# A change to a kernel

A Trainium2 kernel in raw Bass. Each change is traced through the code before it is run; then its result is given, and at the end why.

## The inputs

The reference program's inputs, by name, type and shape:

~~~text
x: float32 [3125, 128]
src: int32 [100000]
dst: int32 [100000]
edge_type_4: int32 [100000]
edge_weight: float32 [100000]
L0_gnn_W1w: float32 [128, 128]
L0_gnn_W1b: float32 [128]
L0_gnn_U1w: float32 [128, 128]
L0_gnn_U1b: float32 [128]
L0_gnn_W2w: float32 [128, 128]
L0_gnn_W2b: float32 [128]
L0_gnn_U2w: float32 [128, 128]
L0_gnn_U2b: float32 [128]
L0_gnn_W3w: float32 [128, 128]
L0_gnn_W3b: float32 [128]
L0_gnn_U3w: float32 [128, 128]
L0_gnn_U3b: float32 [128]
L0_gnn_bn_g: float32 [128]
L0_gnn_bn_b: float32 [128]
L0_gnn_m_w0: float32 [128, 128]
L0_gnn_m_b0: float32 [128]
L0_gnn_m_bng: float32 [128]
L0_gnn_m_bnb: float32 [128]
L0_gnn_m_w1: float32 [128, 128]
L0_gnn_m_b1: float32 [128]
L1_gnn_W: float32 [4, 128, 128]
L1_gnn_attn_src: float32 [4, 4, 32]
L1_gnn_attn_dst: float32 [4, 4, 32]
L1_gnn_bias: float32 [128]
L1_gnn_ln_gamma: float32 [128]
L1_gnn_ln_beta: float32 [128]
L2_gnn_q_w: float32 [128, 128]
L2_gnn_q_b: float32 [128]
L2_gnn_k_w: float32 [128, 128]
L2_gnn_v_w: float32 [128, 128]
L2_gnn_out_w: float32 [128, 128]
L2_gnn_out_b: float32 [128]
L2_gnn_g1: float32 [128]
L2_gnn_b1: float32 [128]
L2_gnn_lin1_w: float32 [512, 128]
L2_gnn_lin1_b: float32 [512]
L2_gnn_lin2_w: float32 [128, 512]
L2_gnn_lin2_b: float32 [128]
L2_gnn_g2: float32 [128]
L2_gnn_b2: float32 [128]
L3_gnn_Wm: float32 [257, 128]
L3_gnn_bm: float32 [128]
L3_gnn_W1: float32 [256, 128]
L3_gnn_b1: float32 [128]
L3_gnn_W2: float32 [128, 128]
L3_gnn_b2: float32 [128]
~~~

## The kernel

This version passes the check below. Parts that the changes do not touch are left out, as marked.

~~~python
from contextlib import ExitStack, contextmanager
import concourse.bass as bass
from concourse import mybir
F32 = mybir.dt.float32
F16 = mybir.dt.float16
BF16 = mybir.dt.bfloat16
I32 = mybir.dt.int32
ALU = mybir.AluOpType
ACT = mybir.ActivationFunctionType
AX = mybir.AxisListType
P = 128
N, D, E = 3125, 128, 100000
NB = -(-N // P)
# ... lines 14 to 17 left out
TURNS = 28
# ... lines 19 to 22 left out
RING = 4
# ... lines 24 to 27 left out
SIZES = [3, 2, 3, 2]
PER_HALF = len(SIZES)
# ... lines 30 to 33 left out
HOTS = 4
# ... lines 35 to 41 left out
BATCH = FOUND * P
# ... lines 43 to 69 left out
ROWS = ["L0_gnn_m_b1", "L1_gnn_bias", "L1_gnn_ln_gamma", "L1_gnn_ln_beta", "L2_gnn_q_b", "L3_gnn_bm", "L3_gnn_b2"]
# ... lines 71 to 74 left out
def hold(eng, sem, value):
    eng.wait_ge(sem, value)
    eng.nop(nofuse=True)
# ... lines 78 to 80 left out
    def sem(name):
        sems.append(nc.alloc_semaphore(f"{of}_{name}"))
        return sems[-1]
# ... lines 84 to 88 left out
def allocate(nc, ctx):
# ... lines 90 to 113 left out
    m.ones = sb("ones", [P, P])
# ... lines 115 to 125 left out
    m.arena = sb("arena", [P, ARENA])
    m.psum = ctx.enter_context(nc.psum_tensor("psum", [P, 8, 512], F32))
# ... lines 128 to 138 left out
    m.keys2 = dram("keys2", [T // HALF, NB * P], F16)
# ... lines 140 to 144 left out
        self.m, self.at = m, 0
# ... lines 146 to 160 left out
def setup_phase(nc, m, I):
    with phase(nc, "setup_phase") as sem:
# ... lines 163 to 201 left out
        hot_made = [sem(f"hot_made{h}") for h in range(2)]
# ... lines 203 to 217 left out
        with nc.Block() as block:
            @block.gpsimd
            def _(eng):
# ... lines 221 to 224 left out
                eng.memset(m.ones[:, :], 1.0).then_inc(const, 1)
# ... lines 226 to 259 left out
            def _(eng):
# ... lines 261 to 265 left out
                with eng.Fori(0, TURNS) as i:
                    eng.dma_start(lanes(m.seg_rows)[:, bass.ds(i * BODY, BODY), :].rearrange("p t f -> p (t f)"), zeros).then_inc(zeroed, 16)
# ... lines 268 to 281 left out
            def _(eng):
# ... lines 283 to 296 left out
                eng.activation(src_c, m.src[:, 0:T], ACT.Identity, bias=centre).then_inc(srcf_made, 1)
# ... lines 298 to 310 left out
                for r, name in enumerate(ROWS):
                    eng.dma_start(m.rows[:, r, :], I[name].partition_broadcast(P)).then_inc(l_small, 16)
# ... lines 313 to 315 left out
                eng.dma_start(m.edge_w[:, :], I["L3_gnn_Wm"][2 * D, :].partition_broadcast(P)).then_inc(l_small, 16)
                eng.wait_ge(l_small, 16 * SMALL)
            @block.tensor
            def _(eng):
# ... lines 320 to 322 left out
                for h in range(2):
                    eng.nop().then_inc(hot_free[h], 1)
                with eng.Fori(0, TURNS) as i:
                    for h in range(2):
                        eng.wait_ge(hot_made[h], 2 * i + 2)
# ... lines 328 to 339 left out
                eng.matmul(ps[:, 6, 64:64 + NB], m.ones[:, :], deg, start=True, stop=True).then_inc(cum_done, 1)
# ... lines 341 to 361 left out
            def _(eng):
# ... lines 363 to 381 left out
                with eng.Fori(0, TURNS) as i:
                    for h in range(2):
                        eng.wait_ge(hot_free[h], i + 1)
                        eng.tensor_tensor(hot_lo[h], spread(iota[:, 0:LOW], 1, [P, HALF, LOW]),
                                          spread(lo[:, bass.ds(i * BODY + h * HALF, HALF)], 2, [P, HALF, LOW]), ALU.is_equal).then_inc(hot_made[h], 1)
                        eng.tensor_tensor(hot_hi[h], spread(iota[:, 0:HIGH], 1, [P, HALF, HIGH]),
                                          spread(hi[:, bass.ds(i * BODY + h * HALF, HALF)], 2, [P, HALF, HIGH]), ALU.is_equal).then_inc(hot_made[h], 1)
# ... lines 389 to 446 left out
def grouped(g):
    first = (g // PER_HALF) * HALF + sum(SIZES[:g % PER_HALF]) + g % PER_HALF
# ... lines 449 to 453 left out
def layer0_edges(nc, m, I):
    with phase(nc, "layer0_edges") as sem:
# ... lines 456 to 460 left out
        keys = [A(HALF, P, dt=F16) for _ in range(2)]
# ... lines 462 to 464 left out
        hot = [A(N + 1, dt=BF16)[:, 0:N] for _ in range(HOTS)]
# ... lines 466 to 475 left out
        first = sem("lane_first_row")
        landed = [sem(f"x_rows_landed{h}") for h in range(2)]
        keys_in = [sem(f"keys_landed{h}") for h in range(2)]
# ... lines 479 to 485 left out
        hot_made, hot_by_scalar = sem("one_hots_made"), sem("one_hots_by_scalar")
        apart = sem("distances_made")
# ... lines 488 to 498 left out
        with nc.Block() as block:
            @block.sync
            def _(eng):
                def load(h, t):
                    eng.dma_start(xr[h], lanes(m.seg_rows)[:, t, :]).then_inc(landed[h], 16)
                def load_keys(h, t):
                    eng.dma_start(keys[h], m.src_lanes[t, :].rearrange("t l -> (t l)").partition_broadcast(P)).then_inc(keys_in[h], 16)
# ... lines 506 to 528 left out
            def _(eng):
                eng.indirect_dma_start(out=xr[1][:, HALF - 1, :], out_offset=None, in_=I["x"],
                                       in_offset=bass.IndirectOffsetOnAxis(ap=m.lane_first[:, 0:1], axis=0)).then_inc(first, 16)
# ... lines 532 to 534 left out
                with eng.Fori(0, TURNS) as i:
                    for g in range(GROUPS):
                        eng.wait_ge(kept, i * GROUPS + g + 2)
                        eng.wait_ge(ranked, (i * GROUPS + g + 1) * 2 + 1)
                        for k in range(len(grouped(g))):
# ... lines 540 to 542 left out
                            eng.nop(nofuse=True).then_inc(passed, 1)
# ... lines 544 to 548 left out
            def _(eng):
# ... lines 550 to 558 left out
                eng.engine_nop().then_inc(hot_made, 1)
                eng.wait_ge(first, 16)
# ... lines 561 to 578 left out
                def one_hot(i, n):
# ... lines 580 to 583 left out
                    eng.tensor_scalar(hot[n % HOTS], m.node_ids, of[:, CENTRED, s:s + 1], None, ALU.is_equal).then_inc(hot_made, 1)
                def group(i, g, started):
# ... lines 586 to 594 left out
                    eng.wait_ge(keys_in[h], 16 * i + 16)
# ... lines 596 to 609 left out
                def turn(i, started):
# ... lines 611 to 619 left out
                    eng.tensor_copy(keeps, m.keep[:, bass.ds(i * BODY, BODY)]).then_inc(staged, 1)
                    eng.tensor_copy(marks[:, SRC, :], m.src[:, bass.ds(i * BODY, BODY)]).then_inc(staged, 1)
# ... lines 622 to 630 left out
                last = TURNS - 1
# ... lines 632 to 638 left out
            def _(eng):
# ... lines 640 to 642 left out
                eng.nop().then_inc(summed, DEEP)
                eng.nop().then_inc(put, PLACED)
                eng.wait_ge(order_set, 1 + DEEP)
                def place(i, n):
# ... lines 647 to 649 left out
                    else:
                        eng.wait_ge(hot_made, turn_of * len(BY_VECTOR) + BY_VECTOR.index(k) + 2)
# ... lines 652 to 673 left out
            def _(eng):
                eng.nop().then_inc(weighed, 1)
                eng.nop().then_inc(kept, 1)
# ... lines 677 to 686 left out
                def one_hot(i, n):
# ... lines 688 to 690 left out
                    eng.activation(hot[n % HOTS], m.node_ids, ACT.Abs, bias=marks[:, CENTRED, s:s + 1], scale=-1.0).then_inc(apart, 1)
                    eng.wait_ge(apart, i * len(BY_SCALAR) + BY_SCALAR.index(n) + 1)
                    eng.activation(hot[n % HOTS], hot[n % HOTS], ACT.Relu, bias=m.ones[:, 0:1], scale=-1.0).then_inc(hot_by_scalar, 1)
                def turn(i, started):
                    eng.wait_ge(weighed, i * BODY + 1)
                    eng.activation(vals, m.val[:, bass.ds(i * BODY, BODY)], ACT.Copy).then_inc(vals_staged, 1)
                    eng.wait_ge(vals_staged, i + 1)
                    for g in range(GROUPS):
                        h, q = g // PER_HALF, g // 2
                        eng.wait_ge(summed, i * GROUPS + g + 1)
                        for k, s in enumerate(grouped(g)):
                            eng.wait_ge(carried, i * BODY + s + 2)
                            eng.activation(xv[g % DEEP][:, k, 0:D], xr[h][:, s % HALF, :], ACT.Copy, scale=vals[:, s:s + 1]).then_inc(weighed, 1)
# ... lines 704 to 707 left out
                        eng.activation(xp[q][:, g % 2, :], xr[h][:, s % HALF, :], ACT.Copy, scale=vals[:, s:s + 1]).then_inc(weighed, 1)
# ... lines 709 to 724 left out
    def __init__(self, eng, sem, start=0):
        self.eng, self.sem, self.n = eng, sem, start
# ... lines 727 to 741 left out
def layer0_nodes(nc, m, I):
    with phase(nc, "layer0_nodes") as sem:
# ... lines 744 to 749 left out
        bias = A(3)
        st_b = A(len(REALCH), 6)
        mv_b = A(2)
        sd_b, scale, shift = A(1), A(1), A(1)
# ... lines 754 to 794 left out
        with nc.Block() as block:
            @block.sync
            def _(eng):
                for k, name in enumerate(("L1_gnn_attn_src", "L1_gnn_attn_dst")):
                    eng.dma_start(attn[:, k, :], I[name].rearrange("r h d -> (r h d)").partition_broadcast(P)).then_inc(attn_in, 16)
# ... lines 800 to 884 left out
            def _(eng):
# ... lines 886 to 889 left out
                def gates(k):
                    at, n = CHUNKS[k]
                    eng.wait_ge(u_sum, k + 1)
                    eng.activation(uT[:, at:at + n], ps[:, u_bank(k), 0:n], ACT.Relu, bias=bias[:, 0:1]).then_inc(u_made, 1)
                    eng.wait_ge(r_sum, k + 1)
                    eng.activation(rT[:, at:at + n], ps[:, k, 0:n], ACT.Relu, bias=bias[:, 1:2]).then_inc(r_made, 1)
                eng.wait_ge(vec, 3)
                in_turns((turned_sum, gates))
                for k, (at, n) in enumerate(CHUNKS):
                    eng.wait_ge(f_sum, k + 1)
                    eng.activation(fT[:, at:at + n], ps[:, f_bank(k), 0:n], ACT.Tanh, bias=bias[:, 2:3]).then_inc(f_made, 1)
                eng.wait_ge(var1, 1)
                eng.activation(sd_b, mv_b[:, 1:2], ACT.Sqrt, bias=m.eps[:, 0:1]).then_inc(root1, 1)
                eng.wait_ge(scale1, 1)
                for k, (at, n) in enumerate(CHUNKS):
                    eng.activation(hT[:, at:at + n], oT[:, at:at + n], ACT.Relu, bias=shift, scale=scale).then_inc(h_made, 1)
                for k, (at, n) in enumerate(CHUNKS):
                    eng.wait_ge(g_sum, k + 1)
                    eng.activation(gT[:, at:at + n], ps[:, k % 2, 0:n], ACT.Identity, bias=c("L0_gnn_m_b0")).then_inc(g_made, 1)
                eng.wait_ge(var2, 1)
                eng.activation(sd_b, mv_b[:, 1:2], ACT.Sqrt, bias=m.eps[:, 0:1]).then_inc(root2, 1)
                eng.wait_ge(scale2, 1)
                for k, (at, n) in enumerate(CHUNKS):
                    eng.activation(h2T[:, at:at + n], gT[:, at:at + n], ACT.Relu, bias=shift, scale=scale).then_inc(h2_made, 1)
                def root(k):
                    b0, b1 = blocks(k)
                    eng.wait_ge(varn, k + 1)
                    eng.activation(sd_n[:, b0:b1], mv_n[:, b0:b1, 1], ACT.Sqrt, bias=m.eps[:, 0:1]).then_inc(rootn, 1)
# ... lines 918 to 1004 left out
        self.before = before
# ... lines 1006 to 1019 left out
    return eng.scalar_tensor_tensor(out=gap, in0=top, scalar=FLOOR, in1=e, op0=ALU.max, op1=ALU.subtract)
# ... lines 1021 to 1026 left out
IN_PSUM = 6
WEIGHED1 = 2
def layer1_edges(nc, m, I):
    with phase(nc, "layer1_edges") as sem:
# ... lines 1031 to 1036 left out
        apart = [apart_sb[:, t, :] if t < HALF - IN_PSUM else m.psum[:, 8 - HALF + t, :] for t in range(HALF)]
        feat = [A(HALF, HS) for _ in range(RING - 1)]
        W = HALF * HS
# ... lines 1040 to 1051 left out
        hot = [A(HALF, REL) for _ in range(2)]
# ... lines 1053 to 1059 left out
        exped, hot_made, masked, filled = sem("exponentials"), sem("relations_staged"), sem("features_apart"), sem("state_columns_filled")
# ... lines 1061 to 1065 left out
        def nth(i, k):
            return i * RING + k
        def half(i, k):
            return (i + k // RING, k % RING)
# ... lines 1070 to 1075 left out
        def edges(i, k):
            return bass.ds(i * (RING * HALF) + k * HALF, HALF)
        def inner(t):
            return t[:, :, 1:COLS].rearrange("p a t -> p t a")
        with nc.Block() as block:
            @block.sync
            def _(eng):
# ... lines 1083 to 1085 left out
                with eng.Fori(0, LOOPS) as i:
                    for k in range(RING):
                        hold(eng, summed, sums_before(i, k) + SUMS1)
                        hold(eng, filled, 2 * nth(i, k) + 4)
                        eng.dma_start(lanes(m.rows1)[:, edges(i, k), :], rows[k % 2]).then_inc(stored, 16)
                        hold(eng, stored, 16 * RING * i + 16 * k + 16)
                        eng.nop().then_inc(rows_free, 1)
            @block.gpsimd
            def _(eng):
                eng.indirect_dma_start(out=ed_first, out_offset=None, in_=m.dst1,
                                       in_offset=bass.IndirectOffsetOnAxis(ap=m.lane_first[:, 0:1], axis=0)).then_inc(ed_first_in, 16)
                with eng.Fori(0, LOOPS) as i:
                    for k in range(RING):
                        hold(eng, staged[k], i + 1)
                        hold(eng, masked, masked_before(i, k) - (RING - 1) * MASKED1)
                        hold(eng, direct, DIRECT * (nth(i, k) + 1))
# ... lines 1102 to 1105 left out
            def _(eng):
# ... lines 1107 to 1118 left out
                eng.nop().then_inc(masked, RING * MASKED1)
                eng.nop().then_inc(direct, DIRECT * RING)
# ... lines 1121 to 1124 left out
                def exponentials(i, k):
                    hold(eng, landed[k], 16 * HALF * (i + 1))
                    eng.activation(idx[k], m.src_rel[:, edges(i, RING + k)], ACT.Copy).then_inc(staged[k], 1)
                    hold(eng, scored, SCORES1 * nth(i, k) + SCORES1 + 1)
                    hold(eng, masked, masked_before(i, k) - MASKED1)
                    eng.activation(hot[k % 2], m.other_rel[:, edges(i, k), :], ACT.Relu, bias=m.ones[:, 0:1]).then_inc(hot_made, 1)
                    eng.activation(ex[k % 2], gap[k % 2], ACT.Exp, scale=-1.0).then_inc(exped, 1)
                    eng.activation(e[:, :, 0:1], fwd[:, :, HALF:COLS], ACT.Copy).then_inc(carried, 1)
                    stage_resets(*half(i, k + 2))
                def set_apart(i, k, ts):
                    for t in ts:
                        eng.wait_ge(summed, sums_before(i, k) - SUMS1 + OLD1 + t + 1)
                        for r in range(REL):
                            eng.activation(apart[t][:, r * D:(r + 1) * D], feat[k][:, t, 0:D], ACT.Copy, scale=hot[k % 2][:, t, r:r + 1]).then_inc(masked, 1)
                def turn(i, last):
                    for k in range(RING):
                        eng.wait_ge(hot_made, nth(i, k) + 1)
                        eng.wait_ge(weighed, weighed_before(i, k) + 2)
                        set_apart(i, k, range(APART // 2))
                        if k + 1 < RING or not last:
                            exponentials(*half(i, k + 1))
                        set_apart(i, k, range(APART // 2, APART))
                        hold(eng, summed, sums_before(i, k))
                        stage_keeps(*half(i, k + 1))
                        eng.wait_ge(rows_free, nth(i, k) + 1)
                        fill((k - 1) % RING)
                exponentials(0, 0)
                with eng.Fori(0, LOOPS - 1) as i:
# ... lines 1153 to 1157 left out
            def _(eng):
# ... lines 1159 to 1189 left out
                def score(i, k, step):
                    now = e[:, :, 1:COLS]
                    eng.wait_ge(scored, SCORES1 * nth(i, k) + step + 1)
                    if step == 0:
                        eng.wait_ge(landed[k], 16 * HALF * (i + 1))
                        eng.wait_ge(marks, nth(i, k) + 1)
# ... lines 1196 to 1201 left out
                    else:
                        if step == 3:
                            eng.wait_ge(carried, nth(i, k) + 1)
                        ins = maxima_step(eng, step - 2, resets[k % 2], e, fwd, top[k], gap[k % 2])
                    ins.then_inc(scored, 1)
                def weigh(i, k, step):
                    if step == 0:
                        eng.wait_ge(exped, nth(i, k) + 1)
# ... lines 1210 to 1214 left out
                def weigh_apart(i, k):
                    for t in range(APART, HALF):
                        ins = eng.tensor_tensor(apart[t].rearrange("p (r a d) -> p r a d", a=H1, d=D1),
# ... lines 1218 to 1220 left out
                def add_up(i, k, scores=True):
# ... lines 1222 to 1224 left out
                    eng.wait_ge(rows_free, nth(i, k) + 2)
                    eng.wait_ge(kept, 2 * nth(i, k) + 2)
# ... lines 1227 to 1231 left out
                    for j in range(HALF):
                        if j < APART:
                            eng.wait_ge(masked, masked_before(i, k) + REL * (j + 1))
                        elif j == APART:
                            eng.wait_ge(direct, DIRECT * (RING + nth(i, k) + 1))
                        v.wait()
                        v.put(eng.scalar_tensor_tensor(out=row[:, j, 0:SUM], in0=row[:, j - 1, 0:SUM] if j else old, scalar=keeps[h][:, j:j + 1],
                                                       in1=apart[j], op0=ALU.mult, op1=ALU.add))
                        if scores and j < SCORES1:
                            score(*half(i, k + 2), j)
                        if j == 1:
                            weigh_apart(i, k)
                        if scores and j >= HALF - 2:
                            weigh(*half(i, k + 2), j - (HALF - 2))
                    v.wait()
                    assert v.n == SUMS1
# ... lines 1248 to 1253 left out
                with eng.Fori(0, LOOPS - 1) as i:
# ... lines 1255 to 1258 left out
                eng.wait_ge(filled, 2 * nth(LOOPS, 0) + 2)
                f.then(eng.tensor_copy(m.lane_end[:, 0:R1], rows[1][:, HALF - 1, :]))
KEPT_AT = ARENA - NB * D
def carry_sums(nc, m, states, chunks, heads):
    with phase(nc, f"carry_sums_{heads}") as sem:
        A = Arena(m)
        W, C, H, DH = chunks * P, chunks, heads, P // heads
# ... lines 1266 to 1273 left out
        part = A(W + C * H)
        ps = m.psum
        assert A.at <= KEPT_AT
        kept_in = m.arena[:, KEPT_AT:KEPT_AT + NB * D].rearrange("p (b f) -> p b f", f=D)
        bias = m.rows[:, ROWS.index("L1_gnn_bias"), :]
# ... lines 1279 to 1287 left out
        with nc.Block() as block:
# ... lines 1289 to 1316 left out
            def _(eng):
# ... lines 1318 to 1359 left out
                for c in range(C):
                    v.put(eng.tensor_tensor(part[:, c * P:(c + 1) * P].rearrange("p (a d) -> p a d", d=DH),
                                            ps[:, 4 + c, 0:P].rearrange("p (a d) -> p a d", d=DH),
                                            spread(dm[:, 1, c * H:(c + 1) * H], 2, [P, H, DH]), ALU.mult))
                    v.put(eng.tensor_tensor(part[:, W + c * H:W + (c + 1) * H], head(c, ps[:, 4 + c, P:2 * P]), dm[:, 1, c * H:(c + 1) * H], ALU.mult))
                v.wait()
                v.put(eng.tensor_tensor(row[:, 0:W + C * H], row[:, 0:W + C * H], part, ALU.add))
# ... lines 1367 to 1369 left out
                if heads == H1:
                    v.then(eng.tensor_tensor(kept_in, m.xN[:, :, :], spread(bias, 1, [P, NB, D]), ALU.add))
def layer1_nodes(nc, m, I):
    with phase(nc, "layer1_nodes") as sem:
# ... lines 1374 to 1392 left out
        assert A.at <= KEPT_AT
# ... lines 1394 to 1406 left out
        with nc.Block() as block:
# ... lines 1408 to 1459 left out
            def _(eng):
# ... lines 1461 to 1464 left out
                def root(n, k):
                    b0, b1 = blocks(k)
                    eng.wait_ge(varn[n], k + 1)
                    eng.activation(sd_n[:, b0:b1], mv_n[:, b0:b1, 1], ACT.Sqrt, bias=m.eps[:, 0:1]).then_inc(rootn[n], 1)
# ... lines 1469 to 1472 left out
                def norm_behind(k):
                    b0, b1 = blocks(k)
                    eng.wait_ge(scaled, k + 1)
                    for b in range(b0, b1):
                        t = eng.activation(m.xN[:, b, :], y[:, b, :], ACT.Identity, bias=behind[:, b:b + 1], scale=sd_n[:, b:b + 1])
                    t.then_inc(x_made, 1)
                def keys_values(k):
# ... lines 1480 to 1482 left out
                    for h in range(2):
# ... lines 1484 to 1487 left out
                        else:
                            eng.nop().then_inc(kv_made, 1)
                in_turns((exponentials, None, lambda k: root(0, k), lambda k: root(1, k), norm_behind, turned, keys_values))
            @block.vector
            def _(eng):
                v = Steps(eng, vec)
                scale = float(D2) ** -0.5
                v.put(eng.tensor_tensor(shifted, m.xN[:, :, :], spread(r("L1_gnn_ln_beta"), 1, [P, NB, D]), ALU.add))
                v.put(eng.tensor_scalar(q_bias, r("L2_gnn_q_b"), scale, None, ALU.mult))
# ... lines 1497 to 1543 left out
                def queries(k):
                    b0, b1 = blocks(k)
                    eng.wait_ge(qkv_sum, k + 1)
                    eng.scalar_tensor_tensor(out=q2[:, b0:b1, :], in0=ps[:, 2 + k % 2, 0:CHUNKS[k][1]].rearrange("p (b f) -> p b f", f=D), scalar=scale,
                                             in1=spread(q_bias, 1, [P, b1 - b0, D]), op0=ALU.mult, op1=ALU.add).then_inc(q_made, 1)
                in_turns((exponents, relations, keep_sums, norm, scales, None, queries))
SCORES2 = 3 + 4
OLD2 = 3
SUMS2 = OLD2 + HALF
HALVES = T // HALF
SIX = 6
assert (NB - 1) % SIX == 0
def layer2_edges(nc, m, I):
    with phase(nc, "layer2_edges") as sem:
        A = Arena(m)
        kv = [A(HALF, 2 * D) for _ in range(RING)]
        q = [A(HALF, D) for _ in range(2)]
        rows = [A(HALF, R2) for _ in range(2)]
        prod = A(HALF, D)
        used_up = m.wt[:, 0:8, :].rearrange("p a b -> p (a b)")
# ... lines 1564 to 1566 left out
        hot = A(NB * P, dt=BF16)
        KEYS = [(0, 13), (13, NB)]
        keys = [m.src_rel[:, 0:13 * P // 2].bitcast(F16), m.other_rel[:, :, :].rearrange("p t r -> p (t r)")[:, 0:(NB - 13) * P].bitcast(F16)]
        lanes_found = A(P, dt=F16)
        block_at, lane_ids = A(NB), A(1)
        found = m.psum[:, 2, 0:2 * D]
        tab = [kv[3 - c].rearrange("p t f -> p (t f)")[:, 0:(b - a) * 2 * D] for c, (a, b) in enumerate(KEYS)]
# ... lines 1574 to 1576 left out
        old = A(D + H2)
        all_keeps = A(D, COLS)
        keeps = [A(HALF) for _ in range(2)]
        resets = [used_up[:, 6 * H2 * COLS + h * (H2 * COLS + 1):6 * H2 * COLS + (h + 1) * (H2 * COLS + 1)] for h in range(2)]
        idx = [A(HALF, dt=I32) for _ in range(RING)]
# ... lines 1582 to 1588 stand in the diff
        begun = sem("buffers_begun")
        last_kept, in_psum = sem("last_queries_kept"), sem("queries_in_psum")
        scored, summed = sem("score_steps_of_this_half"), sem("sum_steps_of_this_half")
        scores_made, olds_made, sums_made = sem("halves_scored"), sem("old_sums_scaled"), sem("halves_summed")
        exped, filled = sem("exponentials"), sem("state_columns_filled")
# ... lines 1594 to 1598 left out
        def nth(i, k):
            return i * RING + k
        def half(i, k):
            return (i + k // RING, k % RING)
        def edges(i, k):
            return bass.ds(i * (RING * HALF) + k * HALF, HALF)
        with nc.Block() as block:
            @block.sync
# ... lines 1607 to 1623 stand in the diff
                        eng.nop().then_inc(rows_free, 1)
                for c, (a, b) in enumerate(KEYS):
                    eng.dma_start(tab[c].rearrange("p (b f) -> p b f", f=2 * D), m.table2.rearrange("(b p) f -> p b f", p=P)[:, a:b, :]).then_inc(tab_in[c], 16)
                for k in range(2):
                    load(0, k)
                eng.dma_start(lanes_found[0:HALVES, :], m.src_lanes[0:T, :].rearrange("(n t) l -> n t l", t=HALF)[:, HALF - 1, :]).then_inc(lanes_in, 16)
# ... lines 1630 to 1636 stand in the diff
                turn(LOOPS - 1, False, True)
            @block.gpsimd
            def _(eng):
                eng.indirect_dma_start(out=prod[:, 0, :], out_offset=None, in_=m.query2,
                                       in_offset=bass.IndirectOffsetOnAxis(ap=m.lane_first[:, 0:1], axis=0)).then_inc(q_first, 16)
                eng.iota(block_at, [[P, NB]], base=-HALF_N, channel_multiplier=0, allow_small_or_imprecise_dtypes=True).then_inc(ids_made, 1)
                eng.iota(lane_ids, [[0, 1]], base=0, channel_multiplier=-1, allow_small_or_imprecise_dtypes=True).then_inc(ids_made, 1)
# ... lines 1644 to 1650 left out
                gather(0, HALF)
                with eng.Fori(1, LOOPS) as i:
                    gather(i, HALF - 1)
            @block.tensor
            def _(eng):
                def block_sums(g, n, first=False, last=False):
                    for p, part in enumerate(part_cols):
                        t = eng.matmul(found, hot[:, bass.ds(g * (SIX * P) + n * P, P)], part[:, bass.ds(g * (SIX * 2 * D) + n * 2 * D, 2 * D)],
                                       start=(first and p == 0), stop=(last and n == SIX and p == 2))
# ... lines 1660 to 1668 stand in the diff
                        t = block_sums((NB - 1) // SIX - 1, 1 + b, last=True)
                    t.then_inc(found_made, 1)
            @block.scalar
            def _(eng):
                def stage_marks(k, at):
                    eng.activation(resets[k % 2][:, 0:H2 * COLS].rearrange("p (a t) -> p a t", t=COLS)[:, :, 1:COLS],
                                   spread(m.reset[:, at], 1, [P, H2, HALF]), ACT.Copy).then_inc(marks, 1)
                    eng.activation(all_keeps[:, :, 1:COLS], spread(m.keep[:, at], 1, [P, D, HALF]), ACT.Copy).then_inc(marks, 1)
# ... lines 1677 to 1683 left out
                def split():
                    for c, (a, b) in enumerate(KEYS):
                        eng.wait_ge(tab_in[c], 16)
                        eng.activation(part_cols[0][:, a * 2 * D:b * 2 * D], tab[c], ACT.Copy).then_inc(high_made, 1)
# ... lines 1688 to 1699 stand in the diff
                    eng.activation(kv[k][:, HALF - 1, :], found, ACT.Copy).then_inc(found_in, 1)
                eng.wait_ge(begun, 6)
                stage_marks(0, edges(0, 0))
                eng.wait_ge(q_first, 16)
                keep_query(0, 0, prod[:, 0, :])
                eng.nop().then_inc(found_in, RING)
# ... lines 1706 to 1708 left out
                def turn(i, first, last):
                    for k in range(RING):
                        h = k % 2
                        hold(eng, landed[k], 16 * ((HALF - 1) * i + HALF))
# ... lines 1713 to 1720 stand in the diff
                        hold(eng, olds_made, nth(i, k) + 1)
                        eng.activation(keeps[h], m.keep[:, edges(i, k)], ACT.Copy).then_inc(kept, 1)
# ... lines 1723 to 1730 stand in the diff
                turn(LOOPS - 1, False, True)
            @block.vector
            def _(eng):
                f = Steps(eng, begun)
# ... lines 1735 to 1747 left out
                def score(i, k, step):
                    if step:
                        eng.wait_ge(scored, step)
                    else:
                        hold(eng, scores_made, nth(i, k) + 1)
# ... lines 1753 to 1757 left out
                    elif step == 1:
                        eng.wait_ge(landed[k], 16 * ((HALF - 1) * i + HALF))
                        eng.wait_ge(found_in, nth(i, k) + 1)
# ... lines 1761 to 1766 left out
                def add_up(i, k, scores=True):
# ... lines 1768 to 1779 left out
                    eng.nop(nofuse=True).then_inc(free[k], 1)
                    eng.nop(nofuse=True).then_inc(olds_made, 1)
                    eng.wait_ge(kept, i * RING + k + 1)
                    eng.wait_ge(filled, 2 * RING * i + 2 * k + 2)
                    for j in range(HALF):
# ... lines 1785 to 1787 left out
                        if scores and 2 <= j < 2 + SCORES2:
                            score(*half(i, k + 1), j - 2)
                    v.wait()
                    eng.nop(nofuse=True).then_inc(sums_made, 1)
                    assert v.n == SUMS2
                eng.wait_ge(ids_made, 2)
                eng.wait_ge(lanes_in, 16)
                eng.tensor_tensor(hot.bitcast(F16)[0:HALVES, :].rearrange("p (b l) -> p b l", l=P), spread(lanes_found[0:HALVES, :], 1, [HALVES, NB, P]),
                                  spread(block_at[0:HALVES, :], 2, [HALVES, NB, P]), ALU.subtract).then_inc(keys_made, 1)
                for c in range(2):
                    a, b = KEYS[c]
                    eng.wait_ge(high_made, c + 1)
                    eng.tensor_tensor(tab[c], tab[c], part_cols[0][:, a * 2 * D:b * 2 * D], ALU.subtract).then_inc(rest_made, 1)
                for c in range(2):
                    a, b = KEYS[c]
# ... lines 1803 to 1809 left out
                with eng.Fori(0, LOOPS - 1) as i:
# ... lines 1811 to 1815 left out
def layer2_nodes(nc, m, I):
    with phase(nc, "layer2_nodes") as sem:
# ... lines 1818 to 1831 left out
        sd_b, scale, shift = A(1), A(1), A(1)
# ... lines 1833 to 1857 left out
        with nc.Block() as block:
# ... lines 1859 to 1940 left out
            def _(eng):
# ... lines 1942 to 1949 left out
                def sums(k):
                    at, n = CHUNKS[k]
                    eng.wait_ge(o_sum, k + 1)
                    eng.activation(sT[:, at:at + n], ps[:, 2 + k % 2, 0:n], ACT.Identity, bias=c("L2_gnn_out_b")).then_inc(s_made, 1)
                in_turns((exponentials, None, values, sums))
                eng.wait_ge(var1, 1)
                eng.activation(sd_b, mv_b[:, 1:2], ACT.Sqrt, bias=m.eps[:, 0:1]).then_inc(root1, 1)
                eng.wait_ge(scale1, 1)
                for k, (at, n) in enumerate(CHUNKS):
                    eng.activation(bT[:, at:at + n], sT[:, at:at + n], ACT.Identity, bias=shift, scale=scale).then_inc(b_made, 1)
                for k, (at, n) in enumerate(CHUNKS):
                    if k >= 2:
                        eng.wait_ge(l2_sum, k - 1)
                    for j in range(FF):
                        eng.wait_ge(l1_sum, FF * k + j + 1)
                        eng.activation(hid[k % 2][:, j, 0:n], ps[:, j, 0:n], ACT.Identity, bias=m.lin1_b[:, j:j + 1]).then_inc(hid_made, 1)
                eng.wait_ge(var2, 1)
                eng.activation(sd_b, mv_b[:, 1:2], ACT.Sqrt, bias=m.eps[:, 0:1]).then_inc(root2, 1)
                eng.wait_ge(scale2, 1)
                for k, (at, n) in enumerate(CHUNKS):
                    eng.activation(sT[:, at:at + n], sT[:, at:at + n], ACT.Identity, bias=shift, scale=scale).then_inc(b2_made, 1)
                def root(k):
                    b0, b1 = blocks(k)
                    eng.wait_ge(varn, k + 1)
                    eng.activation(sd_n[:, b0:b1], mv_n[:, b0:b1, 1], ACT.Sqrt, bias=m.eps[:, 0:1]).then_inc(rootn, 1)
# ... lines 1975 to 1986 left out
            def _(eng):
# ... lines 1988 to 2023 left out
                def norm(var, root, scaled, gamma, beta):
# ... lines 2025 to 2028 left out
                    v.then(eng.tensor_tensor(scale, sd_b, c(gamma), ALU.mult))
                    v.then(eng.tensor_tensor(sd_b, mv_b[:, 0:1], scale, ALU.mult))
# ... lines 2031 to 2069 left out
def layer3_edges(nc, m, I):
    with phase(nc, "layer3_edges") as sem:
# ... lines 2072 to 2077 left out
        parts = [part.rearrange("p (b f) -> p b f", f=D) for part in part_cols]
        keys = A(BATCH, dt=F16)
        hot_cols = A(NB * BATCH, dt=BF16)
        hot = [hot_cols[:, b * BATCH:(b + 1) * BATCH] for b in range(NB)]
# ... lines 2082 to 2087 left out
        found = ps[:, 0:2, :].rearrange("p a c -> p (a c)")[:, 0:BATCH]
# ... lines 2089 to 2096 left out
        keys_in, hot_made, hot_used = sem("keys_landed"), sem("one_hots_made"), sem("one_hots_used")
# ... lines 2098 to 2106 left out
        with nc.Block() as block:
            @block.sync
            def _(eng):
                for k, (a, b) in enumerate(TAB_HALF):
                    eng.dma_start(tab[:, a:b, :], m.table3.rearrange("(b p) f -> p b f", p=P)[:, a:b, :]).then_inc(tab_in[k], 16)
                def load_keys(t):
                    eng.dma_start(keys, m.src_lanes[t, :].rearrange("t l -> (t l)").partition_broadcast(P)).then_inc(keys_in, 16)
                def store(i, h):
                    hold(eng, turned_back[h], i + 1)
                    eng.dma_start(lanes(m.rows3)[:, bass.ds(i * BODY + h * HALF, HALF), :], rows[h]).then_inc(stored[h], 16)
                for h in range(2):
                    eng.nop().then_inc(stored[h], 16)
                load_keys(bass.ds(BODY + BODY - FOUND, FOUND))
                store(0, 0)
                with eng.Fori(1, TURNS - 1) as i:
                    hold(eng, hot_made, i * NB)
                    load_keys(bass.ds(i * BODY + 2 * BODY - FOUND, FOUND))
# ... lines 2124 to 2131 left out
            def _(eng):
# ... lines 2133 to 2141 left out
                with eng.Fori(1, TURNS) as i:
# ... lines 2143 to 2147 left out
            def _(eng):
# ... lines 2149 to 2157 left out
                def next_indices(i, h, before):
                    hold(eng, landed[h], 16 * before)
                    eng.activation(idx[h], m.src[:, bass.ds(i * BODY + BODY + h * HALF, HALF)], ACT.Copy).then_inc(staged[h], 1)
                def scale(i, h, n):
                    eng.wait_ge(scanned, 2 * i + h + 1)
                    if h == 0:
                        eng.activation(act_vals, m.val[:, bass.ds(i * BODY, BODY)], ACT.Copy).then_inc(vals_staged, 1)
                        eng.wait_ge(vals_staged, i + 1)
                    for j in range(n):
                        s = h * HALF + j
                        t = eng.activation(by_edge[:, j + 1, :], m.edge_w[:, :], ACT.Copy, scale=act_vals[:, s:s + 1])
                    t.then_inc(scaled, 1)
                def spread_resets(i, h):
                    hold(eng, scanned, 2 * i + h)
                    eng.activation(resets[h][:, :, 1:HALF + 1],
                                   spread(m.reset[:, bass.ds(i * BODY + h * HALF, HALF)], 1, [P, D, HALF]), ACT.Copy).then_inc(spread_out[h], 1)
# ... lines 2174 to 2180 left out
                scale(0, 0, HALF)
                split()
                next_indices(0, 0, HALF)
                scale(0, 1, HALF)
# ... lines 2185 to 2187 left out
                with eng.Fori(1, TURNS) as i:
                    scale(i, 0, HALF)
# ... lines 2190 to 2193 left out
                    eng.activation(turned_rows, found, ACT.Copy).then_inc(evicted, 1)
                    next_indices(i, 0, i * HALF + HALF)
                    scale(i, 1, HALF - FOUND)
# ... lines 2197 to 2201 left out
            def _(eng):
                def block_sums(g, n, first=False, last=False):
                    for p, part in enumerate(part_cols):
                        for c, w in CHOPS:
                            t = eng.matmul(found[:, c:c + w], part[:, bass.ds(g * (TOGETHER * D) + n * D, D)],
                                           hot_cols[:, bass.ds(g * (TOGETHER * BATCH) + n * BATCH + c, w)],
                                           start=(first and p == 0), stop=(last and n == TOGETHER and p == 2))
                    t.then_inc(hot_used, 1)
                eng.nop().then_inc(turned, 1)
                eng.nop().then_inc(hot_used, NB)
                eng.wait_ge(low_made, 2)
                with eng.Fori(1, TURNS) as i:
                    eng.wait_ge(hot_made, i * NB - NB + 1)
                    block_sums(0, 0, first=True)
                    with eng.Fori(0, (NB - 1) // TOGETHER - 1) as g:
                        hold(eng, hot_made, i * NB - NB + g * TOGETHER + TOGETHER + 1)
                        for n in range(TOGETHER):
                            block_sums(g, 1 + n)
                    eng.wait_ge(hot_made, i * NB)
# ... lines 2221 to 2228 left out
            def _(eng):
# ... lines 2230 to 2244 left out
                def one_hot(k, b):
                    eng.wait_ge(keys_in, 16 * k)
                    eng.wait_ge(hot_used, k * NB - NB + b + 1)
                    eng.tensor_scalar(hot[b], keys, block_ids[:, b:b + 1], None, ALU.is_equal).then_inc(hot_made, 1)
                def half(i, h, n, before, hots):
                    eng.wait_ge(scanned, 2 * i + h + 1)
                    eng.wait_ge(landed[h], 16 * before)
                    eng.wait_ge(scaled, 2 * i + h + 1)
                    eng.tensor_tensor(by_edge[:, 1:n + 1, :], feat[h][:, 0:n, :], by_edge[:, 1:n + 1, :], ALU.add).then_inc(summed, 1)
                    eng.tensor_copy(by_edge[:, 0, :], maxima[1 - h][:, :, HALF]).then_inc(carried, 1)
                    if n < HALF:
                        eng.wait_ge(turned, i + 1)
                        eng.wait_ge(vals_staged, i + 1)
                        for j in range(n, HALF):
                            s = h * HALF + j
                            eng.scalar_tensor_tensor(out=by_edge[:, j + 1, :], in0=m.edge_w[:, :], scalar=act_vals[:, s:s + 1],
                                                     in1=rows_found[:, j - n, :], op0=ALU.mult, op1=ALU.add).then_inc(found_summed, 1)
                    for hot_of in hots[:1]:
                        one_hot(*hot_of)
                    eng.wait_ge(spread_out[h], i + 1)
                    eng.wait_ge(carried, 2 * i + h + 1)
                    eng.wait_ge(summed, 2 * i + h + 2)
                    if n < HALF:
                        eng.wait_ge(found_summed, i * FOUND + 1)
                    eng.wait_ge(turned_back[h], i)
                    eng.tensor_tensor_scan(maxima[h].rearrange("p f t -> p (f t)"), resets[h].rearrange("p f t -> p (f t)"),
                                           msg, -BIG, ALU.add, ALU.max).then_inc(scanned, 1)
                    for hot_of in hots[1:]:
                        one_hot(*hot_of)
# ... lines 2274 to 2281 left out
                last = TURNS - 1
# ... lines 2283 to 2286 left out
def layer3_nodes(nc, m, I, result):
    with phase(nc, "layer3_nodes") as sem:
# ... lines 2289 to 2309 left out
        with nc.Block() as block:
# ... lines 2311 to 2366 left out
            def _(eng):
# ... lines 2368 to 2372 left out
                def relu(k):
                    at, n = CHUNKS[k]
                    eng.wait_ge(h_sum, k + 1)
                    eng.activation(hT[:, at:at + n], ps[:, 4 + k % 2, 0:n], ACT.Relu, bias=m.cols[:, b1:b1 + 1]).then_inc(h_made, 1)
                def root(k):
                    first, last = blocks(k)
                    eng.wait_ge(varn, k + 1)
                    eng.activation(sd_n[:, first:last], mv_n[:, first:last, 1], ACT.Sqrt, bias=m.eps[:, 0:1]).then_inc(rootn, 1)
# ... lines 2381 to 2453 left out
    arrays, I, outs = {}, {}, []
# ... lines 2455 to 2457 left out
        I[name] = nc.dram_tensor(f"in_{name}_dram", a.shape, _mybir.dt.from_np(a.dtype), kind="ExternalInput").ap()
# ... lines 2459 to 2465 left out
~~~

## The check

Each version is built for the chip and then run in the instruction-level simulator with its race detector on. The run must end, and the outputs must be finite and agree with the reference within bounds. A version can fail by a data race, a semaphore race, a deadlock, NaN or inf, wrong values, a read of memory that it has not written, or a refusal by the build. The simulator fills memory that was never written with NaN and refuses most reads of bytes that still belong to an earlier tile.

## Change 1, to the kernel above

~~~diff
--- before.py
+++ after.py
@@ -1582,7 +1582,8 @@
         SUM, MAX = D, D + H2
         q_first, q_in = sem("first_queries_landed"), [sem(f"queries_landed{k}") for k in range(2)]
         ids_made, lanes_in, keys_made, keys_stored = sem("block_ids_made"), sem("found_lanes_landed"), sem("keys_made"), sem("keys_stored")
-        keys_in, apart, hot_made = sem("keys_landed"), sem("keys_apart"), sem("one_hots_made")
+        keys_in, apart, hot_made = ([sem(f"{what}{c}") for c in range(2)] for what in ("keys_landed", "keys_apart", "one_hots_made"))
+        hot_read = sem("first_one_hots_read")
         found_made, found_in = sem("rows_found"), sem("found_rows_kept")
         tab_in = [sem(f"table_landed{c}") for c in range(2)]
         high_made, rest_made, mid_made, low_made = sem("high_parts"), sem("rests"), sem("middle_parts"), sem("low_parts")
@@ -1607,17 +1608,20 @@
             def _(eng):
                 def load(i, k):
                     eng.dma_start(q[k % 2], lanes(m.seg_rows)[:, edges(i, k), :]).then_inc(q_in[k % 2], 16)
-                def load_keys(at):
-                    for c, (a, b) in enumerate(KEYS):
-                        eng.dma_start(keys[c], m.keys2[at, a * P:b * P].rearrange("t l -> (t l)").partition_broadcast(P)).then_inc(keys_in, 16)
+                def load_keys(c, at):
+                    a, b = KEYS[c]
+                    eng.dma_start(keys[c], m.keys2[at, a * P:b * P].rearrange("t l -> (t l)").partition_broadcast(P)).then_inc(keys_in[c], 16)
                 def turn(i, first, last):
                     for k in range(RING):
                         hold(eng, in_psum, i * RING + k + 1)
                         if k < 2 or not last:
                             load(i, k + 2)
                         if (k >= 2 or not first) and (k < 1 or not last):
-                            hold(eng, apart, 2 * (nth(i, k) - 1))
-                            load_keys(bass.ds(i * RING + k + 3, 1))
+                            hold(eng, apart[1], nth(i, k) - 1)
+                            load_keys(1, bass.ds(i * RING + k + RING - 1, 1))
+                        if (k >= 1 or not first) and not last:
+                            hold(eng, apart[0], nth(i, k))
+                            load_keys(0, bass.ds(i * RING + k + RING, 1))
                         hold(eng, sums_made, nth(i, k) + 2)
                         eng.dma_start(lanes(m.rows2)[:, edges(i, k), :], rows[k % 2]).then_inc(stored, 16)
                         hold(eng, stored, 16 * RING * i + 16 * k + 16)
@@ -1630,7 +1634,8 @@
                 eng.wait_ge(keys_made, 1)
                 eng.dma_start(m.keys2, hot.bitcast(F16)[0:HALVES, :]).then_inc(keys_stored, 16)
                 eng.wait_ge(keys_stored, 16)
-                load_keys(bass.ds(RING, 1))
+                for c in range(2):
+                    load_keys(c, bass.ds(RING, 1))
                 turn(0, True, False)
                 with eng.Fori(1, LOOPS - 1) as i:
                     turn(i, False, False)
@@ -1660,9 +1665,15 @@
                     return t
                 eng.wait_ge(low_made, 2)
                 with eng.Fori(1, HALVES - RING + 1) as n:
-                    hold(eng, hot_made, n)
+                    hold(eng, found_in, n + RING - 1)
+                    hold(eng, hot_made[0], n)
                     block_sums(0, 0, first=True)
-                    with eng.Fori(0, (NB - 1) // SIX - 1) as g:
+                    with eng.Fori(0, 2) as g:
+                        for b in range(SIX):
+                            t = block_sums(g, 1 + b)
+                    eng.nop().then_inc(hot_read, 1)
+                    hold(eng, hot_made[1], n)
+                    with eng.Fori(2, (NB - 1) // SIX - 1) as g:
                         for b in range(SIX):
                             block_sums(g, 1 + b)
                     for b in range(SIX):
@@ -1688,12 +1699,14 @@
                     for c, (a, b) in enumerate(KEYS):
                         eng.wait_ge(rest_made, c + 1)
                         eng.activation(part_cols[1][:, a * 2 * D:b * 2 * D], tab[c], ACT.Copy).then_inc(mid_made, 1)
-                def one_hots(i, k):
-                    eng.wait_ge(keys_in, 32 * (nth(i, k) - 3))
-                    for c, (a, b) in enumerate(KEYS):
-                        eng.activation(hot[:, a * P:b * P], keys[c], ACT.Abs, bias=lane_ids[:, 0:1]).then_inc(apart, 1)
-                    eng.wait_ge(apart, 2 * (nth(i, k) - 3))
-                    eng.activation(hot, hot, ACT.Relu, bias=m.ones[:, 0:1], scale=-1.0).then_inc(hot_made, 1)
+                def one_hots(c, f, started):
+                    a, b = KEYS[c]
+                    eng.wait_ge(keys_in[c], 16 * f)
+                    if started:
+                        eng.wait_ge(found_made if c else hot_read, f - 1)
+                    eng.activation(hot[:, a * P:b * P], keys[c], ACT.Abs, bias=lane_ids[:, 0:1]).then_inc(apart[c], 1)
+                    eng.wait_ge(apart[c], f)
+                    eng.activation(hot[:, a * P:b * P], hot[:, a * P:b * P], ACT.Relu, bias=m.ones[:, 0:1], scale=-1.0).then_inc(hot_made[c], 1)
                 def keep_found(i, k):
                     eng.wait_ge(found_made, nth(i, k) - 3)
                     eng.wait_ge(free[k], i + 1)
@@ -1713,8 +1726,6 @@
                         eng.activation(idx[k], m.src[:, edges(i, RING + k)], ACT.Copy).then_inc(staged[k], 1)
                         hold(eng, scores_made, nth(i, k) + 2)
                         eng.activation(ex[h], gap[h], ACT.Exp, scale=-1.0).then_inc(exped, 1)
-                        if (k >= 3 or not first) and (k < 3 or not last):
-                            keep_found(*half(i, k + 1))
                         stage_marks(k + 1, edges(i, k + 1))
                         if k + 1 < RING or not last:
                             keep_query(*half(i, k + 1), by_edge[:, HALF, :])
@@ -1723,8 +1734,12 @@
                         eng.wait_ge(rows_free, i * RING + k + 1)
                         eng.activation(rows[h][:, :, SUM:MAX], gap[h][:, :, 1:COLS].rearrange("p a t -> p t a"), ACT.Exp, scale=-1.0).then_inc(filled, 1)
                         eng.activation(rows[h][:, :, MAX:R2], top[h][:, :, 1:COLS].rearrange("p a t -> p t a"), ACT.Copy).then_inc(filled, 1)
+                        if (k >= 3 or not first) and (k < 3 or not last):
+                            keep_found(*half(i, k + 1))
                         if (k >= 2 or not first) and (k < 2 or not last):
-                            one_hots(*half(i, k + 2))
+                            one_hots(1, nth(i, k) - 1, not first or k > 2)
+                        if (k >= 1 or not first) and (k < 1 or not last):
+                            one_hots(0, nth(i, k), not first or k > 1)
                 turn(0, True, False)
                 with eng.Fori(1, LOOPS - 1) as i:
                     turn(i, False, False)
~~~

### Trace

1. Hunks in order.
 a. `keys_in, apart, hot_made` become pairs, one per key part c; `hot_read` is new.
 b. `load_keys(c, at)` loads one part. Sync's turn waits `apart[1]` at `nth-1` for part 1 of row nth+3, and `apart[0]` at `nth` for part 0 of row nth+4.
 c. The start loads both parts of row RING.
 d. Tensor: a new hold on `found_in`, then `hot_made[0]`, groups 0 and 1, a `nop` incrementing `hot_read`, `hot_made[1]`, groups 2 onward.
 e. Scalar: `one_hots(c, f, started)` per part, with a wait on `hot_read` or `found_made`.
 f. `keep_found` moves behind the fills, and two `one_hots` calls end the half.

2. Shapes. N = 3125 gives NB = 25, so KEYS = (0,13) and (13,25). SIX = 6. block_sums(0,0) reads block 0. Group g reads blocks g*6+1 to g*6+6, so g = 0 and 1 read 1 to 12. Blocks 0..12 are part 0 exactly. `Fori(2, 3)` has g = 2, blocks 13..18; the tail uses g = 3, blocks 19..24, part 1. The split matches the matrices of `hot`. Matmul start is only at block 0, stop only in the tail, so one accumulation group spans the hold.

3. Names. `t = block_sums(g, 1 + b)` needs a return; the context line `return t` ends it. The assignment inside the Fori is then overwritten in the tail by `t = block_sums((NB - 1) // SIX - 1, 1 + b, last=True)` before `t.then_inc(found_made, 1)`. In the first Fori, `t` is unused.

4. `eng.nop().then_inc(hot_read, 1)` follows the matmuls of groups 0 and 1. Is it a completion signal? The Trainium skill's PSUM page states that a nop is a sequencer instruction: the sequencer waits only for prior instructions to be dispatched, not completed, so an increment on a trailing nop may fire while the matmul is in flight. The passing code elsewhere uses `nop(nofuse=True)` after a `v.wait()`, or a nop after a hold on the finishing semaphore (`hold(eng, stored, ...)` before `rows_free`). Here nothing waits on these matmuls' completion before the nop. `t` was assigned but no increment is attached to it.

5. What waits on `hot_read`? Scalar's `one_hots(0, f, started)` waits `hot_read >= f-1`, then writes `hot[:, 0:13*P]` with Abs. Matmuls of round f-1 read `hot[:, 0:13*P]`. Is there another edge that proves those reads done? found_made of round f-1 would prove it: scalar waits it in `keep_found`. Walk the order in a half.

6. Middle trip, nth = m (any middle half). `keep_found(half(i,k+1))` waits `found_made >= m+1-3 = m-2`. Then `one_hots(1, m-1, True)` waits `found_made >= m-2`. Then `one_hots(0, m, True)` waits `hot_read >= m-1`. Round m-1's part-0 reads are what must be over. found_made is known only to m-2 on scalar. So the sole edge is `hot_read`, the nop. Could hot_made[1] or found_in intervene? Tensor round m-1 holds `found_in >= m-1+3 = m+2`. keep_found in half m has raised found_in: initial RING = 4, plus one per keep_found, m-2 of them after half m, giving m+2. So round m-1 begins only after half m's keep_found, and its part 1 needs `hot_made[1] >= m-1`, given by `one_hots(1, m-1)` just before. Scalar then waits for hot_read m-1 while tensor runs groups 0 and 1 of round m-1. So the overwrite follows directly upon the nop.

7. Does the hold after the nop help? `hold(eng, hot_made[1], n)` is a tensor-side wait behind the nop, and orders nothing for scalar. Does scalar's `wait_ge(keys_in[0], 16*f)` prove it? Those keys were loaded after `apart[0] >= nth`, scalar's own earlier instruction; no link to the matmuls. The last matmul of group 1 is therefore unordered with the Abs write of `hot[:, 0:13*P]`, unless the simulator counts a plain nop's increment as completion.

8. How does the kernel treat plain nops? `eng.nop().then_inc(hot_free[h], 1)` in setup is an initial credit; `eng.nop().then_inc(turned, 1)` likewise. In layer1 `eng.nop().then_inc(rows_free, 1)` comes after a hold on `stored`. In `add_up`, `eng.nop(nofuse=True).then_inc(free[k], 1)` stands after left-out lines and the later one after `v.wait()`. Where completion of own work is meant, the printed lines wait first. One form, `engine_nop()`, is used separately, and the VectorE page says an ENGINE_NOP does reach the engine. The plain nop does not.

9. Deadlock. Half 1 (k=1, first): the part 0 call needs k>=1, f = 1, started false since `k > 1` is false; half 2: `one_hots(1, 1, False)`, `one_hots(0, 2, True)` waits hot_read 1. Tensor round 1 holds found_in >= 4, met by the credit, then hot_made[0] 1 from half 1. It reaches the nop without further need. Half 3: keep_found waits found_made 1, which needs hot_made[1] 1 from half 2. No cycle.

10. Sync: part 0 of row 4 goes at the start, f = 1. In half 1 it holds `apart[0] >= 1`, then loads row 5, for f = 2. The Abs at half 1 of scalar raises apart[0] before sync's `sums_made` wait at 3. Part 1 in half 2 holds `apart[1] >= 1`, loading row 5. That Abs sits at the end of scalar's half 2, behind `rows_free`, i*RING+k+1 = 3, which half 0's store precedes, provided rows_free's unseen credits stand as before. No cycle shows. Last turn: T = BODY*TURNS with HALVES rows; part 0 loads stop with `not last`, whose last row is HALVES-1, and part 1 at k = 0 of the last turn has row HALVES-4+3 = HALVES-1. Both stay inside.

11. Counts. Rounds n run 1 to HALVES-4. Part 0 calls end at k = 0 of the last turn, f = HALVES-4; part 1 at k = 1, f = HALVES-4. They agree. The hold on found_in before `start=True` protects `found` from keep_found's read, while the matching part of `hot` beyond 13*P is guarded by `found_made`, carried on `t` itself.

12. Weighing. Nearly every count and slice closes. The open place is part 0 of `hot`: written by Abs after a nop whose increment fires at dispatch, with up to 36 matmuls (two groups of six blocks, three parts) queued. It is met first in half 2, on the first turn. Forecast: a data race between tensor's reads and scalar's write of `hot[:, 0:13 * P]`.

Verdict before the run: it fails with a data race (chance of passing: 14 in 100).

### Result

The version failed with a data race.

~~~text
RaceCondition: Single-core race (core 0)
WRITE(arena) without proper synchronization with prior op READ(arena) which is PE instruction #6443, but this WRITE is only synchronized with PE instructions through #6440.
Prior Instruction I-7637 :  PE Matmult out=[dt.float32@psum_set+1024:[[4096, 128], [1, 256]]] in=[dt.bfloat16@xN_set:[[6400, 128], [1, 256]], dt.bfloat16@arena_set+60288:[[70080, 128], [1, 128]]] start_tensor_calc=False stop_tensor_calc=False tile_size=(128, 128) tile_position=(0, 0) 
Current Instruction I-7948 : ACT Activation wait:S[layer2_edges_first_one_hots_read]>=1 out=[dt.bfloat16@arena_set+60288:[[70080, 128], [1, 1664]]] in=[dt.float16@src_rel_set:[[1680, 128], [1, 1664]], dt.float32@arena_set+31833:[[35040, 128], [1, 1]], 1, 0] func=ActivationFunctionType.Abs  update:S[layer2_edges_keys_apart0]++1
~~~

## Trying a fix

Steps 4 to 6 found it. The Abs on `arena_set+60288`, 1664 elements (13 * P), waits only for `first_one_hots_read` at 1. That proves PE through #6440, while matmul #6443 still reads the same columns. The matmuls ending groups 0 and 1 must raise `hot_read` themselves, giving two counts a round.

~~~diff
--- before.py
+++ after.py
@@ -1672,5 +1672,5 @@
                         for b in range(SIX):
                             t = block_sums(g, 1 + b)
-                    eng.nop().then_inc(hot_read, 1)
+                        t.then_inc(hot_read, 1)
                     hold(eng, hot_made[1], n)
                     with eng.Fori(2, (NB - 1) // SIX - 1) as g:
@@ -1704,5 +1704,5 @@
                     eng.wait_ge(keys_in[c], 16 * f)
                     if started:
-                        eng.wait_ge(found_made if c else hot_read, f - 1)
+                        eng.wait_ge(found_made if c else hot_read, (f - 1) * (1 if c else 2))
                     eng.activation(hot[:, a * P:b * P], keys[c], ACT.Abs, bias=lane_ids[:, 0:1]).then_inc(apart[c], 1)
                     eng.wait_ge(apart[c], f)
~~~

Each trip's last matmul now signals its own completion, and matmuls complete in order, so `2 * (f - 1)` covers every read of part 0 in round f-1. The next increments follow `hot_made[0]` at f, hence follow Scalar's wait, so no semaphore race should arise. Part 1 already rests on `found_made`, raised by a matmul. The risk is a second fault in the moved `keep_found` or the split key loads, whose neighbours are partly left out; the printed counts close. Chance of passing: 87 in 100.

The patched version passed the check.

The run confirms that increments carried by the matmuls, with the doubled count, pass the check; the patched version was not run on a chip. The patch cures the fault and gives up no overlap. The cause's "must raise `hot_read` themselves" is too strong for group 0: the last matmul of group 1 would do. Both raise it because the instruction stands inside `with eng.Fori(0, 2) as g:`, so the first count orders nothing further.

## Why change 1 failed

The deciding rule is from the Trainium skill's PSUM page: a nop runs on the sequencer, which waits only for dispatch of earlier instructions, so its increment is no completion signal.

The kernel before the change waited `found_made` in `keep_found` ahead of `one_hots`; that increment sits on the last matmul. A chip would be exposed too by the PSUM page's rule: reads could meet overwritten one-hots; not run.

The trace in hindsight. Steps 4 to 6 decided it. Step 12's "up to 36 matmuls" leaves out block 0, which adds three, so 39 matmuls read part 0; the pair reported likely lies in block 0. Step 7's doubt, whether a plain nop's increment counts as completion, is settled by the result: the checker does not count it. Step 10's `rows_free` credits and its "T = BODY*TURNS" rested on left-out lines. The deadlock and row-bound checks are not settled by the failing run; the patched version keeps those sync lines and the order of scalar's calls, and ends cleanly.

To carry over. When a change signals that a matmul operand may be overwritten, check that the increment proves the last reading matmul complete: it may sit on that matmul, on a later one or on a drain. A nop's increment alone marks only dispatch of the matmuls before it; it serves where the engine has first waited for their completion.
